# A change to a kernel

A Trainium2 kernel in Tile for eight cores. Each change is traced through the code before it is run; then its result is given, and at the end why.

## The inputs

From the reference program:

~~~python
kernel_name = 'mk_seq_postln_d2_jaxref_r8_3eb1c5'
~~~

The reference program's inputs, by name, type and shape, before any split over the cores:

~~~text
L0_attn_x: bfloat16 [16, 256, 128]
L0_attn_norm_scale: bfloat16 [128]
L0_attn_wq: bfloat16 [128, 16, 64]
L0_attn_wk: bfloat16 [128, 16, 64]
L0_attn_wv: bfloat16 [128, 16, 64]
L0_attn_w_out: bfloat16 [16, 64, 128]
L0_attn_b_out: bfloat16 [128]
L0_ffn_router_w: bfloat16 [128, 8]
L0_ffn_router_b: bfloat16 [8]
L0_ffn_sw1: bfloat16 [128, 256]
L0_ffn_sb1: bfloat16 [256]
L0_ffn_sw2: bfloat16 [256, 128]
L0_ffn_sb2: bfloat16 [128]
L0_ffn_rw1: bfloat16 [8, 128, 256]
L0_ffn_rb1: bfloat16 [8, 256]
L0_ffn_rw2: bfloat16 [8, 256, 128]
L0_ffn_rb2: bfloat16 [8, 128]
L1_attn_Wqkv: bfloat16 [384, 128]
L1_attn_Wproj: bfloat16 [128, 128]
L1_attn_bproj: bfloat16 [128]
L1_ffn_router_w: bfloat16 [8, 128]
L1_ffn_w1: bfloat16 [8, 512, 128]
L1_ffn_w2: bfloat16 [8, 128, 512]
~~~

## The kernel

This version passes the check below. Parts that the changes do not touch are left out, as marked.

~~~python
import contextlib
import random
import concourse.bass as bass
import concourse.tile as tile
from concourse import mybir
from concourse.kernels.custom_comms.operand import DstId, remote_transfer
from concourse.libnrt import PhysicalAddress, get_dma_mask_from_physical, logical_to_physical_core_id
from concourse.masks import make_identity
F32 = mybir.dt.float32
BF = mybir.dt.bfloat16
HF = mybir.dt.float16
ALU = mybir.AluOpType
ACT = mybir.ActivationFunctionType
AX = mybir.AxisListType
LAT = {
    ("P", "P"): 0, ("V", "V"): 127, ("A", "A"): 180, ("G", "G"): 110,
    ("P", "V"): 197, ("P", "A"): 197, ("P", "G"): 197,
    ("V", "P"): 160, ("V", "A"): 130, ("V", "G"): 155,
    ("A", "P"): 160, ("A", "V"): 141, ("A", "G"): 155,
    ("G", "P"): 130, ("G", "V"): 80, ("G", "A"): 100,
    ("G", "D"): 400, ("D", "D"): 700,
}
SWITCH = 1300
CONFIG = (
    474551,
    {
        "0": 24477,
        "a00": 7556,
        "a01": 7510,
        "a02": 10074,
        "a03": 36817,
        "a10": -24075,
        "a11": 7444,
        "a12": -12663,
        "a13": -37584,
        "attn_out0": 13999,
        "attn_out1": -5595,
        "check": -5750,
        "f10": 7946,
        "f11": 16917,
        "f30": 51101,
        "f31": 10169,
        "h000": -36028,
        "h001": 64854,
        "h002": 21733,
        "h010": -41752,
        "h011": -51828,
        "h012": -55087,
        "h100": 83442,
        "h101": -17944,
        "h102": 25314,
        "h103": -19658,
        "h110": 2021,
        "h111": -17572,
        "h112": -19308,
        "h113": -50032,
        "l00": 7442,
        "l01": 16455,
        "l10": -19243,
        "l11": -5870,
        "qk0": 57880,
        "qk1": 2225,
        "qk2": 23045,
        "qk3": -4715,
        "r10": -5055,
        "r11": -30662,
        "r30": -11184,
        "r31": -3441,
        "s100": -9872,
        "s101": -15599,
        "s110": -58789,
        "s111": -17201,
        "s300": 65912,
        "s301": -63629,
        "s310": -38444,
        "s311": -99328,
        "v00": -4061,
        "v01": 27778,
        "v10": -13554,
        "v11": -39502,
    },
    251.7,
)
WARM = 44
SUM0 = False
SUM1 = True
HS = 12
class Plan:
    def __init__(self, limits, ready=None, tag=""):
        self.tag, self.group = tag, 0
        self.limits, self.joint = limits, ((("H", "Y"), 7), (("Y", "M"), 6))
        self.ops, self.writer, self.readers = [], {}, {}
        self.kind, self.users = {}, {}
        self.ready = ready or {}
        self.view = {}
    def op(self, alts, r=(), w=(), ps=(), new=None, table=None, acc=None):
        if isinstance(alts, tuple):
            alts = [alts]
        i = len(self.ops)
        deps, t0 = set(), 0
        for k in list(r) + list(ps):
            if k in self.writer:
                deps.update(self.writer[k])
            t0 = max(t0, self.ready.get(k, 0))
            self.readers.setdefault(k, []).append(i)
        for k in w:
            deps.update(self.readers.get(k, ()))
            deps.update(self.writer.get(k, ()))
            self.writer[k], self.readers[k] = [i], []
        if acc:
            deps.add(self.writer[acc][0])
            self.writer[acc].append(i)
            ps = list(ps) + [acc]
        new = [] if new is None else [new] if isinstance(new, tuple) else new
        for name, cls in new:
            self.kind[name] = cls
            self.users[name] = []
            self.writer[name] = [i]
            ps = list(ps) + [name]
        for k in set(ps):
            self.users[k].append(i)
        deps.discard(i)
        self.ops.append((alts, sorted(deps), new, set(ps), table, t0, self.group))
        return i
    def simulate(self, seed, boost, lean):
        ops, n = self.ops, len(self.ops)
        rnd = random.Random(seed)
        prio = [p + boost.get(o[6], 0) + rnd.uniform(-300, 300) for p, o in zip(self.prio, ops)]
        need = [len(o[1]) for o in ops]
        live = [i for i in range(n) if not need[i]]
        fin, eng, free_at = [0] * n, [None] * n, {}
        now = {"P": 0, "V": 0, "A": 0, "G": 0, "D": 0}
        left = {k: len(u) for k, u in self.users.items()}
        pool = [(0, j) for j in range(8)]
        inuse = {c: 0 for c in self.limits}
        table, held, order = None, {}, []
        clock = Clock()
        data = [None] * n
        for _ in range(n):
            best = None
            for i in live:
                alts, deps, new, ps, tb, t0, _g = ops[i]
                if data[i] is None:
                    data[i] = [max([t0] + [fin[d] + LAT[eng[d], e] for d in deps]) for (e, c, _) in alts]
                bank_t = 0
# ... lines 146 to 151 left out
                for a, (e, c, _) in enumerate(alts):
                    st = max(data[i][a], bank_t, now[e])
                    pen = SWITCH if e == "A" and tb and table and tb != table else 0
                    key = (st + pen + a * lean, -prio[i], c)
                    if best is None or key < best[0]:
                        best = (key, i, a, st, pen)
            if best is None:
                return 1e9, None
            _, i, a, st, pen = best
            alts, deps, new, ps, tb, t0, _g = ops[i]
            e, c, fn = alts[a]
            live.remove(i)
            if e == "P":
                c = clock.run(st, c)
            eng[i], fin[i] = e, st + c + pen
            now[e] = fin[i]
            if e == "A" and tb:
# ... lines 169 to 176 left out
            for k in ps:
                left[k] -= 1
                free_at[k] = max(free_at.get(k, 0), fin[i])
                if not left[k]:
                    pool.append((free_at[k] + 200, held[k]))
                    inuse[self.kind[k]] -= 1
# ... lines 183 to 186 left out
    def solve(self, config):
        ops, n = self.ops, len(self.ops)
        self.succ = [[] for _ in range(n)]
        for i, o in enumerate(ops):
            for d in o[1]:
                self.succ[d].append(i)
        self.prio = [0] * n
        for i in reversed(range(n)):
            e, c, _ = ops[i][0][0]
            self.prio[i] = c + max((self.prio[j] + LAT[e, ops[j][0][0][0]] for j in self.succ[i]), default=0)
        return self.simulate(*config)
    def emit(self, banks, config):
        for i, a, got in self.solve(config)[1]:
            alts, _, new = self.ops[i][:3]
            for (name, _), j in zip(new, got):
                self.view[name] = banks[j]
            alts[a][2]()
def succ_done(succ, need):
    for j in succ:
        need[j] -= 1
        if not need[j]:
            yield j
class Clock:
    WINDOW, ENTRY, START = 3413.3, 3060.0, 8500.0
    def __init__(self):
        self.cols, self.streak = {1: 1e4, 2: 1e4, 3: 1e4}, {0: 0}
    def state(self, k):
        if k not in self.streak:
            prev = self.state(k - 1)
            self.streak[k] = prev + 1 if self.cols.get(k - 1, 0) >= self.ENTRY else 0
        return self.streak[k]
    def run(self, t, ns, count=True):
        k = int((t + self.START) // self.WINDOW)
        s = self.state(k)
        d = ns * (1.95 / 1.2 if s == 0 else 1.95 / 2.4 if s == 1 else 1)
        if count:
            self.cols[k] = self.cols.get(k, 0) + ns * 1.95
        return d
class Half:
    def __init__(self, tile, mode):
        self.tile, self.mode = tile, mode
    def __getitem__(self, at):
        ap = self.tile[at]
        return ap if self.mode[0] == HF else ap.bitcast(self.mode[0])
def mm(n):
    return max(27.0, n * 0.513)
def pe(n, c):
    return n * mm(c)
def dve(n, two=False, ptr=0):
    return n * (0.52 if two else 1.04) + 65 + 60 * ptr
def act(n, ptr=0, sb=False):
    return n * 0.833 + (93 if sb else 50) + 93 * ptr
def input_shard_spec():
    return {"L0_attn_x": (("core_a", "core_b", "hbm"), None, None)}
def kernel(tc, ins, outs):
    nc = tc.nc
    out = outs[0]
    ins = {k: v[tuple(slice(None) for _ in v.shape)] for k, v in ins.items()}
    V, S, G, T, SY = nc.vector, nc.scalar, nc.gpsimd, nc.tensor, nc.sync
    with (
        tc.sbuf_pool(name="wts", bufs=1) as wp,
        tc.sbuf_pool(name="act", bufs=1) as ap,
    ):
        x_sb = ap.tile([128, 2, 2, 128], BF, name="x_sb")
        SY.dma_start(out=x_sb[:], in_=ins["L0_attn_x"].rearrange("b (p t) d -> p b t d", t=2))
        wq = wp.tile([128, 1024], BF, name="wq")
        wk = wp.tile([128, 1024], BF, name="wk")
        wv = wp.tile([128, 1024], BF, name="wv")
        S.dma_start(out=wq[:], in_=ins["L0_attn_wq"].rearrange("d h e -> d (h e)"))
        nsc = wp.tile([128, 1], BF, name="nsc")
        SY.dma_start(out=nsc[:], in_=ins["L0_attn_norm_scale"].unsqueeze(1))
        SY.dma_start(out=wk[:], in_=ins["L0_attn_wk"].rearrange("d h e -> d (h e)"))
        SY.dma_start(out=wv[:], in_=ins["L0_attn_wv"].rearrange("d h e -> d (h e)"))
        wo = wp.tile([128, 8, 128], BF, name="wo")
        SY.dma_start(out=wo[:], in_=ins["L0_attn_w_out"].rearrange("h e d -> (h e) d").rearrange("(t p) d -> p t d", p=128))
        hf4 = wp.tile([128, 4], F32, name="hf4")
        G.memset(hf4[:], -0.5)
        ident = wp.tile([128, 128], BF, name="ident")
        make_identity(nc, ident[:])
        identh = wp.tile([128, 128], HF, name="identh")
        G.tensor_copy(out=identh[:], in_=ident[:])
        ident32 = wp.tile([128, 128], F32, name="ident32")
        G.tensor_copy(out=ident32[:], in_=ident[:])
        rt0 = wp.tile([128, 8], BF, name="rt0")
        SY.dma_start(out=rt0[:], in_=ins["L0_ffn_router_w"])
        w1a = wp.tile([128, 9, 256], BF, name="w1a")
        SY.dma_start(out=w1a[:, 0, :], in_=ins["L0_ffn_sw1"])
        SY.dma_start(out=w1a[:, 1:9, :], in_=ins["L0_ffn_rw1"].rearrange("e d h -> d e h"))
        w2a = wp.tile([128, 9, 2, 128], BF, name="w2a")
        SY.dma_start(out=w2a[:, 0, :, :], in_=ins["L0_ffn_sw2"].rearrange("(t p) d -> p t d", p=128))
        SY.dma_start(out=w2a[:, 1:9, :, :], in_=ins["L0_ffn_rw2"].rearrange("e (t p) d -> p e t d", p=128))
        b1b = wp.tile([128, 18], BF, name="b1b")
        SY.dma_start(out=b1b[:, 0:2], in_=ins["L0_ffn_sb1"].rearrange("(t p) -> p t", p=128), allow_slow_non_contiguous=True)
        SY.dma_start(out=b1b[:, 2:18], in_=ins["L0_ffn_rb1"].rearrange("e (t p) -> p (e t)", p=128), allow_slow_non_contiguous=True)
        one0 = wp.tile([128, 128], BF, name="one0")
        bias = wp.tile([128, 128 + 128 + 8], BF, name="bias")
        rb2 = wp.tile([128, 128], BF, name="rb2")
        V.memset(one0[:], 0.0)
        V.memset(one0[0:1, :], 1.0)
        V.memset(bias[:], 0.0)
        V.memset(rb2[:], 0.0)
        SY.dma_start(out=bias[0:1, 0:128], in_=ins["L0_attn_b_out"].unsqueeze(0))
        SY.dma_start(out=bias[0:1, 128:256], in_=ins["L1_attn_bproj"].unsqueeze(0))
        SY.dma_start(out=bias[0:1, 256:264], in_=ins["L0_ffn_router_b"].unsqueeze(0))
        SY.dma_start(out=rb2[0:8, :], in_=ins["L0_ffn_rb2"])
        SY.dma_start(out=rb2[8:9, :], in_=ins["L0_ffn_sb2"].unsqueeze(0))
        wqkvT = wp.tile([128, 384], BF, name="wqkvT")
        SY.dma_start_transpose(out=wqkvT[:], in_=ins["L1_attn_Wqkv"])
        wpT = wp.tile([128, 128], BF, name="wpT")
        SY.dma_start_transpose(out=wpT[:], in_=ins["L1_attn_Wproj"])
        rt1n = wp.tile([8, 128], BF, name="rt1n")
        SY.dma_start(out=rt1n[:], in_=ins["L1_ffn_router_w"])
        w1b = wp.tile([128, 8, 512], BF, name="w1b")
        SY.dma_start_transpose(out=w1b[:].rearrange("p e h -> p (e h)"), in_=ins["L1_ffn_w1"].rearrange("e h d -> (e h) d"))
        w2b = wp.tile([128, 4, 8, 128], BF, name="w2b")
        w2flat = ins["L1_ffn_w2"].rearrange("e d h -> (e d) h")
        for ht in range(4):
            SY.dma_start_transpose(out=w2b[:, ht, :, :].rearrange("p e d -> p (e d)"), in_=w2flat[:, ht * 128:(ht + 1) * 128])
        mode = [HF]
        def half(shape, name):
            return Half(ap.tile(shape, HF, name=name), mode)
        hT = half([128, 2, 256], "hT")
        hb = ap.tile([128, 4, 128], F32, name="hb")
        nscf = wp.tile([128, 1], F32, name="nscf")
        b1f = wp.tile([128, 18], F32, name="b1f")
        rt1 = wp.tile([128, 8], BF, name="rt1")
        wqkvP = wp.tile([128, 384], BF, name="wqkvP")
# ... lines 314 to 316 left out
        NP = 6
        pbuf = [ap.tile([128, 2, 2, 256], BF, name=f"p{i}") for i in range(NP)]
        o_sbs = [half([128, 2, 16, 64], f"o_sb{b}") for b in range(2)]
        oTs = [half([128, 8, 256], f"oT{b}") for b in range(2)]
        rza = ap.tile([128, 2, 8, 2, 2], F32, name="rza")
        off = ap.tile([128, 68], F32, name="off")
        xs = {}
        for n in (1, 2, 3):
            for b in range(2):
                xs[n, b] = (ap.tile([128, 2, 128], HF, name=f"x{n}{b}"), ap.tile([128, 256], HF, name=f"xT{n}{b}"))
        x4 = [ap.tile([128, 2, 128], BF, name=f"x4{b}") for b in range(2)]
        wt0 = half([128, 2, 2, 128], "wt0")
        qkvs = {(b, t): half([128, 400], f"qkv{b}{t}") for b in range(2) for t in range(2)}
        cache = {}
        def small(shape, name, dt=F32):
            if name not in cache:
                cache[name] = half([128] + shape, name) if dt == HF else ap.tile([128] + shape, dt, name=name)
            return cache[name]
        yss = {(b, t): small([128], f"ys{b}{t}") for b in range(2) for t in range(2)}
        accs = {(b, t): small([128], f"acc{b}{t}") for b in range(2) for t in range(2)}
        zs = [small([2, 8, 128], f"z{b}", HF) for b in range(2)]
        prs = [small([16, 16, 8], f"pr{t}", BF) for t in range(2)]
        pr2s = [small([16, 9, 16], f"pr2{t}", HF) for t in range(2)]
        g3s = [[small([2, 256], f"g3{b}{i}", BF) for i in range(8)] for b in range(2)]
        bfv = lambda ps: ps.bitcast(BF)
        every = [ap.tile([128, 8, 256], BF, name=f"every{b}") for b in range(2)]
        box, stack = {}, contextlib.ExitStack()
        A = Plan(
            {"H": 4, "Y": 2, "M": 5},
            ready={"x": 2300, "nsc": 3200, "wq": 3400, "wk": 4200, "wv": 5000, "wo": 6000},
        )
        def layernorm(P, yn, n, b, t, final=False):
            nm = f"{n}{b}{t}"
            st, mv, ve, rstd, nb = (small([w], k + nm) for k, w in (("st", 6), ("mv", 2), ("ve", 1), ("rstd", 1), ("nb", 1)))
            if yn:
                ys, yk = yss[b, t], f"ys{b}{t}"
                y = lambda: P.view[yn][:, 0:128]
                P.op(("V", 198, lambda: V.bn_stats(out=st[:], in_=y())), ps=[yn], w=["st" + nm])
                P.op(("A", 157, lambda: S.copy(out=ys[:], in_=y())), ps=[yn], w=[yk])
            else:
                ys, yk = accs[b, t], f"acc{b}{t}"
                P.op(("V", 198, lambda: V.bn_stats(out=st[:], in_=ys[:])), r=[yk], w=["st" + nm])
            P.op(("V", 75, lambda: V.bn_aggr(out=mv[:], in_=st[:])), r=["st" + nm], w=["mv" + nm])
            P.op(("V", 69, lambda: V.tensor_scalar(ve[:], mv[:, 1:2], 1e-5, None, op0=ALU.add)), r=["mv" + nm], w=["ve" + nm])
            if n == 3 and mode[0] == HF:
                j = 64 + 2 * b + t
                P.op(("V", 70, lambda: V.scalar_tensor_tensor(out=off[:, j:j + 1], in0=ve[:], scalar=1e30, in1=ve[:], op0=ALU.min, op1=ALU.not_equal)), r=["ve" + nm], w=[f"off{b}{t}"])
            P.op(("G", 505, lambda: G.tensor_tensor(out=rstd[:], in0=ve[:], in1=hf4[:, 0:1], op=ALU.pow)), r=["ve" + nm], w=["rstd" + nm])
            norm = lambda dst: V.tensor_scalar(dst, ys[:], mv[:, 0:1], rstd[:], op0=ALU.subtract, op1=ALU.mult)
            if final:
                P.op(("V", 256, lambda: norm(x4[b][:, t, :])), r=["rstd" + nm, yk], w=[f"x4{b}{t}"])
                return
            x, xT = xs[n, b]
            P.op(("V", 256, lambda: norm(x[:, t, :])), r=["rstd" + nm, yk], w=["xh" + nm])
            transp(P, x[:, t, :], xT[:, t * 128:(t + 1) * 128], "xh" + nm, "xhT" + nm, HF)
        def transp(P, src, dst, rk, wk_, dt=None):
            pn = "tp" + wk_
            dt = dt or mode[0]
            tp = lambda: P.view[pn].bitcast(dt)[:, 0:128]
            P.op(("P", 107, lambda: T.transpose(tp(), src, (identh if dt == HF else ident)[:])), r=[rk], new=(pn, "M"))
            P.op([("V", 131, lambda: V.tensor_copy(out=dst, in_=tp())), ("A", 157, lambda: S.copy(out=dst, in_=tp()))], ps=[pn], w=[wk_])
        ss, rs = small([4], "ss"), small([4], "rs")
        for t in range(4):
            junk = small([128], f"junk{t}", BF)
            xt = x_sb[:, t // 2, t % 2, :]
            if t < 2:
                A.op(("A", 293, lambda t=t, junk=junk, xt=xt: S.activation(junk[:], xt, ACT.Square, accum_out=ss[:, t:t + 1])), r=["x"], w=[f"ss{t}"], table="exp")
            else:
                A.op(("V", 260, lambda t=t, junk=junk, xt=xt: V.scalar_tensor_tensor(out=junk[:], in0=xt, scalar=1.0, in1=xt, op0=ALU.mult, op1=ALU.mult, accum_out=ss[:, t:t + 1])), r=["x"], w=[f"ss{t}"])
        A.op(("V", 71, lambda: V.tensor_scalar(ss[:], ss[:], 1.0 / 128, 1e-6, op0=ALU.mult, op1=ALU.add)), r=[f"ss{t}" for t in range(4)], w=["ss"])
        A.op(("G", 983, lambda: G.tensor_tensor(out=rs[:], in0=ss[:], in1=hf4[:], op=ALU.pow)), r=["ss"], w=["rs"])
        A.op(("V", 70, lambda: V.tensor_copy(out=nscf[:], in_=nsc[:])), r=["nsc"], w=["nscf"])
        for t in range(4):
            A.op(("V", 163, lambda t=t: V.tensor_scalar(hb[:, t, :], x_sb[:, t // 2, t % 2, :], rs[:, t:t + 1], None, op0=ALU.mult)), r=["rs"], w=[f"hb{t}"])
        def rows(P):
            for b in range(2):
                for t2 in range(2):
                    t = 2 * b + t2
                    pn = f"htp{t}"
                    P.op(("P", 262, lambda t=t, pn=pn: T.transpose(P.view[pn][:, 0:128], hb[:, t, :], ident32[:])), r=[f"hb{t}"], new=(pn, "M"))
                    P.op(("V", 258, lambda b=b, t2=t2, pn=pn: V.tensor_scalar(hT[:, b, t2 * 128:(t2 + 1) * 128], P.view[pn][:, 0:128], nscf[:], None, op0=ALU.mult)), r=["nscf"], ps=[pn], w=[f"hT{t}"])
        rows(A)
        HT = [f"hT{t}" for t in range(4)]
        def const(P, cost, fn, w):
            P.op(("G", cost, fn), w=w)
        def proj(P, hp, which):
            P.group = f"qk{hp // 2}"
            w, dst, key = {"q": (wq, qT, "wq"), "k": (wk, kT, "wk")}[which]
            pn = f"pj{which}{hp}"
            P.op(("P", mm(512), lambda: T.matmul(P.view[pn], lhsT=w[:, hp * 128:(hp + 1) * 128], rhs=hT[:].rearrange("p b t -> p (b t)"), start=True, stop=True)), r=HT + [key], new=(pn, "M"))
            d = dst[:, hp, :, :].rearrange("p b t -> p (b t)")
            P.op([("V", dve(512), lambda: V.tensor_copy(out=d, in_=P.view[pn])), ("A", act(512), lambda: S.copy(out=d, in_=P.view[pn]))], ps=[pn], w=[f"{which}{hp}"])
        def proj_v(P, b, hf, t2):
            pn = f"pv{b}{hf}{t2}"
            P.group = f"v{b}{hf}"
            P.op(("P", mm(512), lambda: T.matmul(P.view[pn], lhsT=hT[:, b, t2 * 128:(t2 + 1) * 128], rhs=wv[:, hf * 512:(hf + 1) * 512], start=True, stop=True)), r=[f"hT{2 * b + t2}", "wv"], new=(pn, "M"))
            d = v0[:, b, t2, hf * 8:(hf + 1) * 8, 0:64]
            src = lambda: P.view[pn].rearrange("p (h e) -> p h e", e=64)
            P.op([("V", dve(512), lambda: V.tensor_copy(out=d, in_=src())), ("A", act(512), lambda: S.copy(out=d, in_=src()))], ps=[pn], r=["v1s"], w=[f"v{b}{hf}{t2}"])
        def attn_pair(P, b, hp):
            sn, on = f"s{b}{hp}", f"o{b}{hp}"
            A.group = f"a{b}{hp // 2}"
            i = b * 8 + hp
            p, pk = pbuf[i % NP], f"p{i % NP}"
            def scores():
                for kt in range(2):
                    for j in range(2):
                        T.matmul(P.view[f"{sn}{j}"][:, kt * 256:(kt + 1) * 256], lhsT=kT[64 * j:64 * j + 64, hp, b, kt * 128:(kt + 1) * 128], rhs=qT[64 * j:64 * j + 64, hp, b, :], start=True, stop=True)
            def pv():
                o_ps = P.view[on][:, 0:260].rearrange("p (q j e) -> p q j e", q=2, j=2)
                for j in range(2):
                    for qt in range(2):
                        for kt in range(2):
                            T.matmul(o_ps[:, qt, j, :], lhsT=p[:, j, kt, qt * 128:(qt + 1) * 128], rhs=v0[:, b, kt, 2 * hp + j, :], start=kt == 0, stop=kt == 1)
            rz = rza[:, b, hp, :, :]
            ov = lambda: P.view[on][:, 0:260].rearrange("p (q j e) -> p q j e", q=2, j=2)
            P.op(("P", 440, scores), r=[f"q{hp}", f"k{hp}"], new=[(f"{sn}{j}", "H") for j in range(2)])
            for j in range(2):
                P.op(("A", act(512), lambda j=j: S.activation(p[:, j, :, :].rearrange("p k q -> p (k q)"), P.view[f"{sn}{j}"], ACT.Exp, scale=0.125)), ps=[f"{sn}{j}"], w=[f"{pk}{j}"], table="exp")
            P.op(("P", 330, pv), r=[pk + "0", pk + "1", f"v{b}{hp // 4}0", f"v{b}{hp // 4}1"], new=(on, "M"))
            P.op(("V", 90, lambda: V.reciprocal(out=rz, in_=ov()[:, :, :, 64])), ps=[on], w=[f"rz{b}{hp}"])
            P.op(("V", 340, lambda: V.tensor_tensor(out=o_sbs[b][:, :, 2 * hp:2 * hp + 2, :], in0=ov()[:, :, :, 0:64], in1=rz.unsqueeze(3).to_broadcast([128, 2, 2, 64]), op=ALU.mult)), r=[f"rz{b}{hp}"], ps=[on], w=[f"os{b}{hp}"])
        def attn_out(P, b):
            ov = o_sbs[b][:].rearrange("p q h e -> p q (h e)")
            oT = oTs[b]
            for c in range(4):
                pn = f"ot{b}{c}"
                def tr(c=c, pn=pn):
                    ps = P.view[pn].bitcast(mode[0]).rearrange("p (c q) -> p c q", q=256)
                    for cc in range(2):
                        for qt in range(2):
                            T.transpose(ps[:, cc, qt * 128:(qt + 1) * 128], ov[:, qt, (2 * c + cc) * 128:(2 * c + cc + 1) * 128], (identh if mode[0] == HF else ident)[:])
                src = lambda pn=pn: P.view[pn].bitcast(mode[0])[:, 0:512].rearrange("p (c q) -> p c q", q=256)
                P.op(("P", 4 * 70, tr), r=[f"os{b}{2 * c}", f"os{b}{2 * c + 1}"], new=(pn, "M"))
                P.op([("V", dve(512, True), lambda c=c, src=src: V.tensor_copy(out=oT[:, 2 * c:2 * c + 2, :], in_=src())), ("A", act(512), lambda c=c, src=src: S.copy(out=oT[:, 2 * c:2 * c + 2, :], in_=src()))], ps=[pn], w=[f"oT{b}{c}"])
            for t in range(2):
                yn = f"y0{b}{t}"
                def mmy(t=t, yn=yn):
                    y = P.view[yn][:, 0:128]
                    T.matmul(y, lhsT=ident[:], rhs=x_sb[:, b, t, :], start=True, stop=False)
                    T.matmul(y, lhsT=one0[:], rhs=bias[:, 0:128], start=False, stop=False)
                    for c in range(8):
                        T.matmul(y, lhsT=oT[:, c, t * 128:(t + 1) * 128], rhs=wo[:, c, :], start=False, stop=c == 7)
# ... lines 460 to 474 left out
        def router(P, n, b, rw, has_b, wts, wk_):
# ... lines 476 to 480 left out
            def logits():
                for t in range(2):
                    c = slice(t * 128, (t + 1) * 128)
                    T.matmul(ps()[:, t, :], lhsT=xT[:, c], rhs=rw[:], start=True, stop=not has_b)
                    if has_b:
                        T.matmul(ps()[:, t, :], lhsT=one0[:], rhs=bias[:, 256:264], start=False, stop=True)
# ... lines 487 to 489 left out
            def v(cost, fn, r, w, eng="V"):
                P.op((eng, cost, fn), r=[k + nm for k in r], w=[w + nm])
            P.op(("V", 81, lambda: V.tensor_copy(out=f["lg"][:], in_=ps())), ps=[pn], w=["lg" + nm])
            def top():
                for t in range(2):
                    V.max(out=f["m8"][:, t, :], in_=f["lg"][:, t, :])
            v(154, top, ["lg"], "m8")
            v(85, lambda: V.tensor_tensor(out=f["dl"][:], in0=f["lg"][:], in1=f["m8"][:, :, 0:1].to_broadcast([128, 2, 8]), op=ALU.subtract), ["lg", "m8"], "dl")
# ... lines 498 to 505 left out
            P.op(("V", 85, lambda: V.tensor_tensor(out=wts, in0=f["em"][:], in1=rsm[:].unsqueeze(2).to_broadcast([128, 2, 8]), op=ALU.mult)), r=["em" + nm, "rsm" + nm], w=[wk_])
        def second(P, n, b, gs, w2, wts, wk_, z, extra, extra_r, on_dve, final=False):
            nm = f"{n}{b}"
            nh = len(w2[0])
# ... lines 510 to 514 left out
                    def two(e=e, t=t, yn=yn, g=g):
                        for ht in range(nh):
                            T.matmul(P.view[yn][:, (e % 4) * 128:(e % 4 + 1) * 128], lhsT=g[ht][0][:, t * 128:(t + 1) * 128], rhs=w2[e][ht], start=ht == 0, stop=ht == nh - 1)
# ... lines 518 to 524 left out
                        P.op(("V", 258, lambda t=t, e=e, yn=yn, acc=acc, src=src: V.scalar_tensor_tensor(out=acc, in0=P.view[yn][:, (e % 4) * 128:(e % 4 + 1) * 128], scalar=wts[:, t, e:e + 1], in1=src, op0=ALU.mult, op1=ALU.add)), r=[wk_, f"acc{b}{t}" if e else f"xh{nm}{t}", f"yq{nm}{e}{t}"], ps=[yn], w=[f"acc{b}{t}"])
                    elif e % 4 == 3:
                        gr = e // 4
                        P.op(("V", 602, lambda t=t, gr=gr, yn=yn: V.tensor_tensor(out=z[:, t, 4 * gr:4 * gr + 4, :], in0=P.view[yn].rearrange("p (e d) -> p e d", e=4), in1=wts[:, t, 4 * gr:4 * gr + 4].unsqueeze(2).to_broadcast([128, 4, 128]), op=ALU.mult)), r=[wk_], ps=[yn], w=[f"z{b}{gr}{t}"])
            def finish():
                P.group = "f" + nm
                for t in range(2):
                    yn = f"y{nm}{t}"
                    if on_dve:
                        rk = extra_r(t)
                        if rk:
                            P.op(("P", pe(len(rk), 128), lambda t=t, yn=yn: extra(P.view[yn][:, 0:128], t, True)), r=rk, new=(yn, "M"))
                            P.op(("V", 198, lambda t=t, yn=yn: V.tensor_tensor(out=accs[b, t][:], in0=P.view[yn][:, 0:128], in1=accs[b, t][:], op=ALU.add)), r=[f"acc{b}{t}"], ps=[yn], w=[f"acc{b}{t}"])
                        layernorm(P, None, n + 1, b, t, final)
                        continue
                    def mix(t=t, yn=yn):
                        y = P.view[yn][:, 0:128]
                        T.matmul(y, lhsT=identh[:], rhs=xs[n, b][0][:, t, :], start=True, stop=False)
                        extra(y, t)
                        for e in range(8):
                            T.matmul(y, lhsT=ident[:], rhs=z[:, t, e, :], start=False, stop=e == 7)
                    P.op(("P", pe(9 + len(extra_r(t)), 128), mix), r=[f"xh{nm}{t}", f"z{b}0{t}", f"z{b}1{t}"] + extra_r(t), new=(yn, "M"))
                    layernorm(P, yn, n + 1, b, t, final)
            return step, finish
        g0 = [small([18, 256], f"g0{b}", HF) for b in range(2)]
        wTs = [small([256], f"wT{b}", HF) for b in range(2)]
        def l0_router(P, b):
            router(P, 1, b, rt0, True, wt0[:, b, :, 0:8], f"wt0{b}")
        def l0_hidden(P, b, e):
            xT, g, pn = xs[1, b][1], g0[b], f"h1{b}{e}"
            P.group = f"h0{b}{e // 3}"
            def h1():
                for i in range(2):
                    T.matmul(P.view[pn][:, i * 256:(i + 1) * 256], lhsT=w1a[:, e, i * 128:(i + 1) * 128], rhs=xT[:], start=True, stop=True)
            P.op(("P", pe(2, 256), h1), r=[f"xhT1{b}{t}" for t in range(2)], new=(pn, "H"))
            for i in range(2):
                u = 2 * e + i
                P.op(("A", act(256, 1), lambda u=u, i=i: S.activation(g[:, u, :], P.view[pn][:, i * 256:(i + 1) * 256], ACT.Gelu, bias=b1f[:, u:u + 1])), ps=[pn], w=[f"g0{b}{u}"], table="gelu")
        def l0_ffn(P, b, first=0):
            g, wT = g0[b], wTs[b]
            if not first:
                l0_router(P, b)
            def extra(y, t, alone=False):
                T.matmul(y, lhsT=wT[:, t * 128:(t + 1) * 128], rhs=rb2[:], start=alone, stop=False)
                for ht in range(2):
                    T.matmul(y, lhsT=g[:, ht, t * 128:(t + 1) * 128], rhs=w2a[:, 0, ht, :], start=False, stop=alone and ht == 1)
            step, finish = second(P, 1, b, lambda e, ht: (g[:, 2 + 2 * e + ht, :], f"g0{b}{2 + 2 * e + ht}"), [[w2a[:, 1 + e, ht, :] for ht in range(2)] for e in range(8)], wt0[:, b, :, 0:8], f"wt0{b}", zs[b], extra, lambda t: [f"wT{b}{t}", f"g0{b}0", f"g0{b}1"], SUM0)
            for e in range(9):
# ... lines 573 to 579 left out
        def l1_ffn(P, b):
            xT = xs[3, b][1]
            wts = small([2, 8], f"wts1{b}")
            wk_ = f"wts1{b}"
            z = zs[b]
            router(P, 3, b, rt1, False, wts[:], wk_)
            gk = {}
            step, finish = second(P, 3, b, lambda e, ht: (gk[e, ht // 2][:, ht % 2, :], f"g3{b}{(2 * e + ht // 2) % 8}"), [[w2b[:, ht, e, :] for ht in range(4)] for e in range(8)], wts, wk_, z, lambda y, t: None, lambda t: [], SUM1, final=True)
            for e in range(8):
                P.group = f"h1{b}{e // 2}"
                for h2 in range(2):
                    pn = f"h3{b}{e}{h2}"
                    def h1(e=e, h2=h2, pn=pn):
                        for i in range(2):
                            ht = 2 * h2 + i
                            T.matmul(P.view[pn][:, i * 256:(i + 1) * 256], lhsT=w1b[:, e, ht * 128:(ht + 1) * 128], rhs=xT[:], start=True, stop=True)
                    i3 = (2 * e + h2) % 8
                    g = g3s[b][i3]
                    gk[e, h2] = g
                    P.op(("P", pe(2, 256), h1), r=[f"xhT3{b}{t}" for t in range(2)], new=(pn, "H"))
                    P.op(("A", act(512), lambda g=g, pn=pn: S.activation(g[:].rearrange("p i q -> p (i q)"), P.view[pn], ACT.Gelu)), ps=[pn], w=[f"g3{b}{i3}"], table="gelu")
                step(e)
            finish()
        def l1_attn(P, b):
            for t in range(2):
                nm = f"{b}{t}"
                P.group = "l" + nm
                c = slice(t * 128, (t + 1) * 128)
                qkv = qkvs[b, t]
                qn, sn, on, yn = "qk" + nm, "sc" + nm, "o1" + nm, "y2" + nm
                P.op(("P", mm(384), lambda c=c, qn=qn: T.matmul(P.view[qn][:, 0:384], lhsT=xs[2, b][1][:, c], rhs=wqkvP[:], start=True, stop=True)), r=["xhT2" + nm, "wqkvP"], new=(qn, "M"))
                P.op(("A", act(384), lambda qkv=qkv, qn=qn: S.copy(out=qkv[:, 0:384], in_=P.view[qn][:, 0:384])), r=["qkvo"], ps=[qn], w=["qkv" + nm])
                q = qkv[:, 0:128].rearrange("p (h c) -> p h c", c=8)
                k = qkv[:, 128:256].rearrange("p (h c) -> p h c", c=8)
                vv = qkv[:, 256:400].rearrange("p (c h) -> p c h", h=16)
                pr = prs[t]
                mx, dl, p, rz = small([16], "mx" + nm), small([16, 16], "dl1" + nm), small([16, 16], "pa" + nm, HF), small([16], "rzb" + nm)
                pr2 = pr2s[t]
                o_sb, oT = small([128], "o1s" + nm, HF), small([128], "o1T" + nm, HF)
                for (e, h0, h1, cost) in (("V", 0, HS, dve(HS * 128, True)), ("G", HS, 16, (16 - HS) * 128 * 1.95 + 80)):
                    E = V if e == "V" else G
                    n = h1 - h0
                    P.op((e, cost, lambda E=E, pr=pr, q=q, k=k, h0=h0, h1=h1, n=n: E.tensor_tensor(out=pr[:, h0:h1], in0=q[:, h0:h1].unsqueeze(2).to_broadcast([128, n, 16, 8]), in1=k.unsqueeze(1).to_broadcast([128, n, 16, 8]), op=ALU.mult)), r=["qkv" + nm], w=[f"pr{e}{t}"])
                sc = lambda sn=sn: P.view[sn][:, 0:256]
                def dot(pr=pr, sc=sc):
                    for d in range(8):
                        T.matmul(sc(), lhsT=ident[:], rhs=pr[:, :, :, d].rearrange("p h g -> p (h g)"), start=d == 0, stop=d == 7)
                P.op(("P", pe(8, 256), dot), r=[f"prV{t}", f"prG{t}"], new=(sn, "M"))
                sc3 = lambda sc=sc: sc().rearrange("p (h g) -> p h g", g=16)
                P.op(("V", 331, lambda mx=mx, sc3=sc3: V.tensor_reduce(out=mx[:], in_=sc3(), axis=AX.X, op=ALU.max)), ps=[sn], w=["mx" + nm])
                P.op(("V", 335, lambda mx=mx, dl=dl, sc3=sc3: V.tensor_tensor(out=dl[:], in0=sc3(), in1=mx[:].unsqueeze(2).to_broadcast([128, 16, 16]), op=ALU.subtract)), r=["mx" + nm], ps=[sn], w=["dl1" + nm])
                P.op(("A", 307, lambda p=p, dl=dl: S.activation(p[:], dl[:], ACT.Exp, scale=0.125)), r=["dl1" + nm], w=["pa" + nm], table="exp")
                for (e, h0, h1, cost) in (("V", 0, HS, dve(HS * 144, True)), ("G", HS, 16, (16 - HS) * 144 * 1.95 + 80)):
                    E = V if e == "V" else G
                    n = h1 - h0
                    P.op((e, cost, lambda E=E, pr2=pr2, p=p, vv=vv, h0=h0, h1=h1, n=n: E.tensor_tensor(out=pr2[:, h0:h1], in0=p[:, h0:h1].unsqueeze(2).to_broadcast([128, n, 9, 16]), in1=vv.unsqueeze(1).to_broadcast([128, n, 9, 16]), op=ALU.mult)), r=["pa" + nm, "qkv" + nm], w=[f"pr2{e}{t}"])
                def wsum(pr2=pr2, on=on):
                    for g in range(16):
                        T.matmul(P.view[on][:, 0:144], lhsT=ident[:], rhs=pr2[:, :, :, g].rearrange("p h c -> p (h c)"), start=g == 0, stop=g == 15)
                P.op(("P", pe(16, 144), wsum), r=[f"pr2V{t}", f"pr2G{t}"], new=(on, "M"))
                o3 = lambda on=on: P.view[on][:, 0:144].rearrange("p (h c) -> p h c", c=9)
                P.op(("V", 165, lambda rz=rz, o3=o3: V.reciprocal(out=rz[:], in_=o3()[:, :, 8])), ps=[on], w=["rzb" + nm])
                P.op(("V", 202, lambda rz=rz, o3=o3, o_sb=o_sb: V.tensor_tensor(out=o_sb[:].rearrange("p (h c) -> p h c", c=8), in0=o3()[:, :, 0:8], in1=rz[:].unsqueeze(2).to_broadcast([128, 16, 8]), op=ALU.mult)), r=["rzb" + nm], ps=[on], w=["o1s" + nm])
                transp(P, o_sb[:], oT[:], "o1s" + nm, "o1T" + nm)
                def outp(t=t, yn=yn, oT=oT):
                    y = P.view[yn][:, 0:128]
                    T.matmul(y, lhsT=identh[:], rhs=xs[2, b][0][:, t, :], start=True, stop=False)
                    T.matmul(y, lhsT=one0[:], rhs=bias[:, 128:256], start=False, stop=False)
                    T.matmul(y, lhsT=oT[:], rhs=wpT[:], start=False, stop=True)
                P.op(("P", pe(3, 128), outp), r=["o1T" + nm, "xh2" + nm], new=(yn, "M"))
                layernorm(P, yn, 3, b, t)
        def wperm():
            wsrc = wqkvT[:].rearrange("p (h x c) -> p x h c", h=16, x=3)
            G.tensor_copy(out=wqkvP[:, 0:256].rearrange("p (x h c) -> p x h c", x=2, c=8), in_=wsrc[:, 0:2, :, :])
            G.tensor_copy(out=wqkvP[:, 256:384].rearrange("p (c h) -> p h c", c=8), in_=wsrc[:, 2, :, :])
        def router1():
            T.transpose(bfv(A.view["r1"])[:, 0:8], rt1n[:], ident[0:8, 0:8])
        A.ready.update({"rt1n": 18000, "wqkvT": 18000, "b1b": 18000})
        A.op(("G", 900, wperm), r=["wqkvT"], w=["wqkvP"])
        A.op(("P", 60, router1), r=["rt1n"], new=("r1", "M"))
        A.op(("V", 70, lambda: V.tensor_copy(out=rt1[:], in_=bfv(A.view["r1"])[:, 0:8])), ps=["r1"], w=["rt1"])
        A.op(("V", 80, lambda: V.tensor_copy(out=b1f[:], in_=b1b[:])), r=["b1b"], w=["b1f"])
        def enter():
            for b in range(2):
                G.memset(every[b][:, 0, 0:1], 0.0)
            box["cc"] = stack.enter_context(tc.collective(replica_groups=[list(range(8))], shared_outs=[x[:] for x in every], sems=2))
        A.ready["loaded"] = 28000
        A.op(("G", 200, enter), r=["loaded"], w=["cc"])
        def memsets():
            for b in range(2):
                G.memset(every[b][:], 0.0)
            fixed()
        def fixed():
            G.memset(wt0[:], 0.0)
            G.memset(wt0[:, :, :, 8:9], 1.0)
            for b in range(2):
                for t in range(2):
                    G.memset(qkvs[b, t][:, 384:400], 1.0)
        A.op(("G", 3000, memsets), r=["rs"], w=["wt0s"])
        def rest(P):
            for i, (part, b) in enumerate(((attn_out, 0), (attn_out, 1), (l0_ffn, 0), (l0_ffn, 1), (l1_attn, 0), (l1_attn, 1), (l1_ffn, 0), (l1_ffn, 1))):
                P.group = part.__name__ + str(b)
                part(P, b)
        rest(A)
        A.group = "check"
        clip, bad = small([64], "clip"), small([1], "bad", BF)
        flag = ap.tile([1, 1], mybir.dt.int32, name="flag")
        ones = wp.tile([128, 1], BF, name="ones")
        rzf = rza[:].rearrange("p b h q j -> p (b h q j)")
        A.op(("G", 40, lambda: G.memset(ones[:], 1.0)), r=["rs"], w=["ones"])
        A.op(("V", 132, lambda: V.tensor_scalar(clip[:], rzf, 1e-25, 1e25, op0=ALU.max, op1=ALU.min)), r=[f"rz{b}{h}" for b in range(2) for h in range(8)], w=["clip"])
        A.op(("V", 132, lambda: V.tensor_tensor(out=off[:, 0:64], in0=clip[:], in1=rzf, op=ALU.not_equal)), r=["clip"], w=["off"])
        A.op(("V", 132, lambda: V.tensor_reduce(out=bad[:], in_=off[:], axis=AX.X, op=ALU.max)), r=["off"] + [f"off{b}{t}" for b in range(2) for t in range(2)], w=["bad"])
        A.op(("P", 30, lambda: T.matmul(A.view["bad"][0:1, 0:1], lhsT=bad[:], rhs=ones[:], start=True, stop=True)), r=["bad", "ones"], new=("bad", "M"))
        A.op(("V", 67, lambda: V.tensor_copy(out=flag[:], in_=A.view["bad"][0:1, 0:1])), ps=["bad"], w=["flag"])
        def emit(P, config=(0, {}, 0)):
            with tc.manual_schedule(), tc.psum_pool(name="ps", bufs=1) as psp:
                P.emit([psp.tile([128, 512], F32, name=f"bank{i}")[:] for i in range(8)], config)
        def fallback():
            mode[0] = BF
            F = Plan(A.limits)
# ... lines 701 to 713 left out
            with tc.psum_pool(name="psf", bufs=2) as pf, tc.sbuf_pool(name="sbf", bufs=2) as sf:
                for b in range(2):
                    of = o_sbs[b][:].rearrange("p q h e -> p (q h e)")
                    with tc.For_i(0, 8) as hp:
                        qc, kc = sf.tile([128, 256], BF, name="qc"), sf.tile([128, 256], BF, name="kc")
                        vc, oc = sf.tile([128, 2, 130], BF, name="vc"), sf.tile([128, 2, 128], BF, name="oc")
# ... lines 720 to 723 left out
                        for j in range(2):
                            for qt in range(2):
                                r = slice(64 * j, 64 * j + 64)
                                sc = pf.tile([128, 256], F32, name="sc")
                                T.matmul(sc[:], lhsT=qc[r, qt * 128:(qt + 1) * 128], rhs=kc[r, :], start=True, stop=True)
                                m = sf.tile([128, 1], F32, name="m")
                                V.tensor_reduce(out=m[:], in_=sc[:], axis=AX.X, op=ALU.max)
                                V.tensor_scalar(m[:], m[:], -0.125, None, op0=ALU.mult)
                                p = sf.tile([128, 256], BF, name="p")
                                S.activation(p[:], sc[:], ACT.Exp, scale=0.125, bias=m[:])
                                pt = pf.tile([128, 2, 128], BF, name="pt")
                                pT = sf.tile([128, 2, 128], BF, name="pT")
# ... lines 736 to 738 left out
                                o = pf.tile([128, 65], F32, name="o")
                                for kt in range(2):
                                    T.matmul(o[:], lhsT=pT[:, kt, :], rhs=vc[:, kt, 65 * j:65 * j + 65], start=kt == 0, stop=kt == 1)
                                rz = sf.tile([128, 1], F32, name="rz")
# ... lines 743 to 746 left out
            F = Plan(A.limits)
            rest(F)
            emit(F)
        with tc.psum_pool(name="psw", bufs=1) as pw:
            idle = pw.tile([128, 128], F32, name="idle")
# ... lines 752 to 785 left out
~~~

## The check

Each version is built for the chip and then run in the instruction-level simulator with its race detector on. The run must end, and the outputs must be finite and agree with the reference within bounds. A version can fail by a data race, a semaphore race, a deadlock, NaN or inf, wrong values, a read of memory that it has not written, or a refusal by the build. The simulator fills memory that was never written with NaN and refuses most reads of bytes that still belong to an earlier tile. Tile gives a tile its slot at its first write; tiles of one tag take their slots in the order in which the code first writes them, while other ready work may be reordered; a deadlock over slots is found when the kernel is built. The race detector takes semaphore waits and drains, with what follows from them, as order. Queue order serves between TensorE's matmuls and transposes, except in the row-tile case below; on another engine it does not order a compute instruction's write after an earlier compute instruction's read, whatever the distance. It also counts as data races, when nothing orders them, two engines on one PSUM bank and 32-partition quadrant, reads included; two matmuls from different row tiles of one tiling mode into one bank and quadrant; and two Pool instructions in which different Q7 cores both read or both write the same 16 partitions, the cores being counted from each operand's start partition. A wait on an engine's compute instruction covers its earlier compute instructions. Most reads of SBUF or PSUM bytes last written under another tensor's name are refused, padding included.

## Change 1, to the kernel above

~~~diff
--- before.py
+++ after.py
@@ -22,64 +22,64 @@
 }
 SWITCH = 1300
 CONFIG = (
-    474551,
+    843556,
     {
-        "0": 24477,
-        "a00": 7556,
-        "a01": 7510,
-        "a02": 10074,
-        "a03": 36817,
-        "a10": -24075,
-        "a11": 7444,
+        "0": 21437,
+        "a00": 9161,
+        "a01": 9237,
+        "a02": 12451,
+        "a03": 31966,
+        "a10": -25151,
+        "a11": 8856,
         "a12": -12663,
-        "a13": -37584,
-        "attn_out0": 13999,
-        "attn_out1": -5595,
-        "check": -5750,
-        "f10": 7946,
-        "f11": 16917,
-        "f30": 51101,
-        "f31": 10169,
-        "h000": -36028,
-        "h001": 64854,
-        "h002": 21733,
-        "h010": -41752,
-        "h011": -51828,
+        "a13": -36216,
+        "attn_out0": 21596,
+        "attn_out1": -6097,
+        "check": -4165,
+        "f10": 24075,
+        "f11": 19373,
+        "f30": 48777,
+        "f31": 7616,
+        "h000": -37373,
+        "h001": 71020,
+        "h002": 25428,
+        "h010": -39403,
+        "h011": -52508,
         "h012": -55087,
-        "h100": 83442,
-        "h101": -17944,
-        "h102": 25314,
-        "h103": -19658,
-        "h110": 2021,
+        "h100": 85971,
+        "h101": -16649,
+        "h102": 38005,
+        "h103": -24877,
+        "h110": 1692,
         "h111": -17572,
-        "h112": -19308,
-        "h113": -50032,
-        "l00": 7442,
-        "l01": 16455,
-        "l10": -19243,
-        "l11": -5870,
-        "qk0": 57880,
-        "qk1": 2225,
-        "qk2": 23045,
-        "qk3": -4715,
-        "r10": -5055,
-        "r11": -30662,
-        "r30": -11184,
-        "r31": -3441,
-        "s100": -9872,
-        "s101": -15599,
-        "s110": -58789,
-        "s111": -17201,
-        "s300": 65912,
-        "s301": -63629,
-        "s310": -38444,
-        "s311": -99328,
-        "v00": -4061,
-        "v01": 27778,
-        "v10": -13554,
-        "v11": -39502,
+        "h112": -19652,
+        "h113": -52050,
+        "l00": 2458,
+        "l01": 4096,
+        "l10": -25447,
+        "l11": -3204,
+        "qk0": 58788,
+        "qk1": 2531,
+        "qk2": 28027,
+        "qk3": -7518,
+        "r10": -5467,
+        "r11": -32430,
+        "r30": -10616,
+        "r31": -1878,
+        "s100": -13625,
+        "s101": -14818,
+        "s110": -78251,
+        "s111": -19146,
+        "s300": 68881,
+        "s301": -50147,
+        "s310": -43288,
+        "s311": -104292,
+        "v00": -1426,
+        "v01": 28249,
+        "v10": -12849,
+        "v11": -48886,
     },
-    251.7,
+    158.3,
 )
 WARM = 44
 SUM0 = False
@@ -263,6 +263,8 @@
         G.memset(hf4[:], -0.5)
         ident = wp.tile([128, 128], BF, name="ident")
         make_identity(nc, ident[:])
+        nident = wp.tile([128, 128], BF, name="nident")
+        G.tensor_scalar(nident[:], ident[:], -1.0, None, op0=ALU.mult)
         identh = wp.tile([128, 128], HF, name="identh")
         G.tensor_copy(out=identh[:], in_=ident[:])
         ident32 = wp.tile([128, 128], F32, name="ident32")
@@ -342,12 +344,12 @@
         every = [ap.tile([128, 8, 256], BF, name=f"every{b}") for b in range(2)]
         box, stack = {}, contextlib.ExitStack()
         A = Plan(
-            {"H": 4, "Y": 2, "M": 5},
+            {"H": 4, "Y": 4, "M": 4},
             ready={"x": 2300, "nsc": 3200, "wq": 3400, "wk": 4200, "wv": 5000, "wo": 6000},
         )
         def layernorm(P, yn, n, b, t, final=False):
             nm = f"{n}{b}{t}"
-            st, mv, ve, rstd, nb = (small([w], k + nm) for k, w in (("st", 6), ("mv", 2), ("ve", 1), ("rstd", 1), ("nb", 1)))
+            st, mv, rstd, nb = (small([w], k + nm) for k, w in (("st", 6), ("mv", 2), ("rstd", 1), ("nb", 1)))
             if yn:
                 ys, yk = yss[b, t], f"ys{b}{t}"
                 y = lambda: P.view[yn][:, 0:128]
@@ -357,17 +359,17 @@
                 ys, yk = accs[b, t], f"acc{b}{t}"
                 P.op(("V", 198, lambda: V.bn_stats(out=st[:], in_=ys[:])), r=[yk], w=["st" + nm])
             P.op(("V", 75, lambda: V.bn_aggr(out=mv[:], in_=st[:])), r=["st" + nm], w=["mv" + nm])
-            P.op(("V", 69, lambda: V.tensor_scalar(ve[:], mv[:, 1:2], 1e-5, None, op0=ALU.add)), r=["mv" + nm], w=["ve" + nm])
             if n == 3 and mode[0] == HF:
                 j = 64 + 2 * b + t
-                P.op(("V", 70, lambda: V.scalar_tensor_tensor(out=off[:, j:j + 1], in0=ve[:], scalar=1e30, in1=ve[:], op0=ALU.min, op1=ALU.not_equal)), r=["ve" + nm], w=[f"off{b}{t}"])
-            P.op(("G", 505, lambda: G.tensor_tensor(out=rstd[:], in0=ve[:], in1=hf4[:, 0:1], op=ALU.pow)), r=["ve" + nm], w=["rstd" + nm])
+                P.op(("V", 70, lambda: V.scalar_tensor_tensor(out=off[:, j:j + 1], in0=mv[:, 1:2], scalar=1e30, in1=mv[:, 1:2], op0=ALU.min, op1=ALU.not_equal)), r=["mv" + nm], w=[f"off{b}{t}"])
+            P.op(("G", 505, lambda: G.tensor_scalar(rstd[:], mv[:, 1:2], 1e-5, -0.5, op0=ALU.add, op1=ALU.pow)), r=["mv" + nm], w=["rstd" + nm])
+            P.op([("G", 100, lambda: G.scalar_tensor_tensor(out=nb[:], in0=mv[:, 0:1], scalar=-1.0, in1=rstd[:], op0=ALU.mult, op1=ALU.mult))], r=["rstd" + nm], w=["nb" + nm])
             norm = lambda dst: V.tensor_scalar(dst, ys[:], mv[:, 0:1], rstd[:], op0=ALU.subtract, op1=ALU.mult)
+            norma = lambda dst: S.activation(dst, ys[:], ACT.Identity, scale=rstd[:], bias=nb[:])
+            x, xT = xs[n, b] if not final else (x4[b], None)
+            P.op([("V", 256, lambda: norm(x[:, t, :])), ("A", 300, lambda: norma(x[:, t, :]))], r=["rstd" + nm, "nb" + nm, yk], w=["xh" + nm])
             if final:
-                P.op(("V", 256, lambda: norm(x4[b][:, t, :])), r=["rstd" + nm, yk], w=[f"x4{b}{t}"])
                 return
-            x, xT = xs[n, b]
-            P.op(("V", 256, lambda: norm(x[:, t, :])), r=["rstd" + nm, yk], w=["xh" + nm])
             transp(P, x[:, t, :], xT[:, t * 128:(t + 1) * 128], "xh" + nm, "xhT" + nm, HF)
         def transp(P, src, dst, rk, wk_, dt=None):
             pn = "tp" + wk_
@@ -613,7 +615,7 @@
                 k = qkv[:, 128:256].rearrange("p (h c) -> p h c", c=8)
                 vv = qkv[:, 256:400].rearrange("p (c h) -> p c h", h=16)
                 pr = prs[t]
-                mx, dl, p, rz = small([16], "mx" + nm), small([16, 16], "dl1" + nm), small([16, 16], "pa" + nm, HF), small([16], "rzb" + nm)
+                mx, p, rz = small([16], "mx" + nm, BF), small([16, 16], "pa" + nm, HF), small([16], "rzb" + nm)
                 pr2 = pr2s[t]
                 o_sb, oT = small([128], "o1s" + nm, HF), small([128], "o1T" + nm, HF)
                 for (e, h0, h1, cost) in (("V", 0, HS, dve(HS * 128, True)), ("G", HS, 16, (16 - HS) * 128 * 1.95 + 80)):
@@ -627,8 +629,8 @@
                 P.op(("P", pe(8, 256), dot), r=[f"prV{t}", f"prG{t}"], new=(sn, "M"))
                 sc3 = lambda sc=sc: sc().rearrange("p (h g) -> p h g", g=16)
                 P.op(("V", 331, lambda mx=mx, sc3=sc3: V.tensor_reduce(out=mx[:], in_=sc3(), axis=AX.X, op=ALU.max)), ps=[sn], w=["mx" + nm])
-                P.op(("V", 335, lambda mx=mx, dl=dl, sc3=sc3: V.tensor_tensor(out=dl[:], in0=sc3(), in1=mx[:].unsqueeze(2).to_broadcast([128, 16, 16]), op=ALU.subtract)), r=["mx" + nm], ps=[sn], w=["dl1" + nm])
-                P.op(("A", 307, lambda p=p, dl=dl: S.activation(p[:], dl[:], ACT.Exp, scale=0.125)), r=["dl1" + nm], w=["pa" + nm], table="exp")
+                P.op(("P", mm(256), lambda mx=mx, sc=sc: T.matmul(sc(), lhsT=nident[:], rhs=mx[:].unsqueeze(2).to_broadcast([128, 16, 16]), start=False, stop=True, skip_group_check=True)), r=["mx" + nm], acc=sn)
+                P.op(("A", act(256), lambda p=p, sc=sc: S.activation(p[:].rearrange("p h g -> p (h g)"), sc(), ACT.Exp, scale=0.125)), ps=[sn], w=["pa" + nm], table="exp")
                 for (e, h0, h1, cost) in (("V", 0, HS, dve(HS * 144, True)), ("G", HS, 16, (16 - HS) * 144 * 1.95 + 80)):
                     E = V if e == "V" else G
                     n = h1 - h0
~~~

### Trace

1. The hunks, in order.
- CONFIG: new seed, boosts and lean. Only the emission order, the engine choices and the assignment of banks of plan `A` move.
- `nident`: new [128,128] BF tile in `wp`, 256 bytes per partition, written by Pool.
- Limits: `"Y": 2, "M": 5` become `"Y": 4, "M": 4`; `H` stays 4. `fallback` uses them too, through `A.limits`.
- `layernorm`: `ve` goes (4 bytes per name). `off` reads `mv[:, 1:2]`, `rstd` comes from one Pool `tensor_scalar`, and `nb` is now written and read.
- Normalisation: VectorE or ScalarE alternatives. The final one is written through `x = x4[b]`, and its key changes from `x4bt` to `xh4bt`.
- `l1_attn`: `dl` goes, 1024 bytes for each of four names. `mx` becomes BF. The subtraction becomes a matmul into bank `sn`, and Exp reads `sn`.

2. CONFIG. A different order can only choose among ops whose `need` has reached zero, because `live` starts with those and is extended through successors. Keys such as "h103" are only looked up by `boost.get(o[6], 0)`, so a stale key is harmless. If no op can be placed, `simulate` returns `1e9, None`, and `emit` would fail at `[1]` being None. Part of `simulate` is left out, so step 4 examines this only through the printed limits.

3. `nident`. `make_identity(nc, ident[:])` precedes `G.tensor_scalar(nident[:], ident[:], -1.0, None, op0=ALU.mult)`, so `ident` is written under its own name first. Both operands start at partition 0, so core k works on partitions 16k to 16k+15 of each. BF in SBUF is ordinary Pool work. Off-diagonal entries become -0.0, which adds nothing to finite products. The tile is written before `emit` begins. Space falls overall: 256 bytes come and about 4 KiB of `dl1` go.

4. Bank limits. Eight banks exist. The joint caps are H+Y ≤ 7 and Y+M ≤ 6. With H=4 and M=4 all eight are held and no Y fits; with Y=4, H is at most 3 and M at most 2. Can a class be starved for ever?
- An M bank is freed by its evacuating V or A ops. For `sn` these are the reduce, the matmul and Exp, none of which needs a new bank.
- An H bank of attention is freed by Exp into `pbuf`; its ring of six waits for `pv`, which needs an M bank, and M banks drain by themselves.
- An H bank of the L1 FFN is freed by Gelu into `g3s`, a ring of eight per batch. With e=0, h2=0 the slot is 0; with e=4, h2=0 it is `(2*4+0) % 8` = 0 again, so that Gelu waits for `two` of e=0, which needs a Y bank.
- Four Y banks equal the two batches times two t, so the wider cap eases this case.

A stuck arrangement would need H filled with later experts while Y is held by groups waiting for earlier ones. The printed lines do not force that; the filter itself is left out. No failure follows.

5. `rstd`. `G.tensor_scalar(rstd[:], mv[:, 1:2], 1e-5, -0.5, op0=ALU.add, op1=ALU.pow)` computes (var+1e-5)^-0.5, which the old pair computed. `mv` is F32 in SBUF, written by `bn_aggr`; `r=["mv" + nm]` orders it and Tile supplies the semaphore. `pow` on Pool was already used as a `tensor_tensor` operator; the Trainium skill does not say that the scalar form is excluded.

6. `nb`. `G.scalar_tensor_tensor(out=nb[:], in0=mv[:, 0:1], scalar=-1.0, in1=rstd[:], op0=ALU.mult, op1=ALU.mult)` gives -mean·rstd. Its neighbour on Pool wrote `rstd`. The Trainium skill warns that consecutive Pool instructions are no barrier between Q7 cores; here every operand starts at partition 0, so each core reads its own partitions, and the dependence on `rstd` is tracked besides. Whether the builder offers this form on Pool is not shown; nothing printed forbids it, and its operands are all F32 SBUF.

7. `off`. `min(var, 1e30) != var` replaces the same test on var+1e-5. A finite ordinary variance gives 0 both ways and inf gives 1. The write key `off{b}{t}` is unchanged, so `bad` still waits for it.

8. Normalisation. `norma` is Identity(rstd·ys + nb) = (ys-mean)·rstd, equal to `norm` up to rounding. Scale and bias are [128,1] F32 pointers, which ACTIVATE takes. Identity sits in the filler functions of the sets, so omitting `table` is consistent. `r` holds both `rstd` and `nb`, so the plan places either alternative after both. The conditional parses as `x, xT = (xs[n, b] if not final else (x4[b], None))`, and `return` precedes the use of `xT`. Each call of `layernorm` has its own closure, so `x`, `t` and `nb` are not rebound.

9. Who reads `x4`? The key `x4bt` has no printed reader. Plan readers of it could only be in lines left out. Because `fallback` reruns `rest` and rewrites `x4`, a consumer naturally follows both; Tile tracks the tile itself, whatever the plan's key. Nothing printed contradicts this.

10. `mx` in BF. `V.tensor_reduce(out=mx[:] ... op=ALU.max)` into BF might meet the low-precision refusal. The passing code already has `small([1], "bad", BF)` reduced by max from F32 `off`; a maximum accumulates no rounding. `small` with BF yields a plain tile, so `mx[:]` does not switch type in fallback. Rounding the row maximum shifts every g of a head alike, and the constant column of `vv` gives the denominator from the same `p`, so the shift cancels.

11. The added matmul. For b=0, t=0, `dot` writes `sc00` with start at d=0 and stop at d=7. The bits for columns 0:256 are set in all four quadrants. The next matmul uses `start=False`, so it adds: -I·mx broadcast over g gives s-mx at column 16h+g, matching "p (h g)". Could another group's start clear the bits in between? `acc=sn` puts the op in `users[sn]`, and Exp has `ps=[sn]`, so the bank goes back only after Exp. `skip_group_check=True` covers addition after a stop.

12. Shapes and dtypes there: `nident` BF, `mx` BF, rhs [128,16,16] with a zero inner step, 256 columns; output [128,256] F32, 1024 bytes in one bank. The ranks differ but the element counts agree; a moving operand may have several free dims. A refusal over rank is possible but unsupported.

13. Collision in bank `sn`. The reduce on VectorE reads it; the matmul has `r=["mx" + nm]`, so it starts after the reduce has completed. Exp's `ps=[sn]` takes `writer[sn]`, which holds `dot` and, by `self.writer[acc].append(i)`, the matmul. PE, DVE, PE and ACT are thus strictly chained, as in b=1, t=1.

14. Exp. Input `sc()` is 256 F32 from PSUM and output `p` is 256 elements in HF, or BF in fallback. The removed `dl` has no remaining printed reader. Arguments exceed zero only by the BF rounding of `mx` times 0.125, far from HF overflow for ordinary scores.

15. Weighing. No certain fault was found. The riskiest access is the `start=False` matmul into `sn` after VectorE has read it; `acc=sn` with `r=["mx" + nm]` closes it. Remaining doubt lies in builder acceptance of the Pool forms and the 3-D rhs, and in the unseen bank filter. A pass is expected.

Verdict before the run: it passes the check (chance of passing: 80 in 100).

### Result

The version was refused by the build.

~~~text
AssertionError: tensor_scalar on nc.gpsimd: op0=add and op1=pow must each be one of bypass, add, subtract, mult, max, min, is_equal, is_gt, is_ge, is_le, is_lt, the Pool engine's TENSOR_SCALAR op set (neuron-cc: NCC_IXCG966 "Instruction engine check failed (Pool)"; a bit-vector op pair is a Vector-engine-only form there, NCC_IBIR766). not_equal and the bit-vector ops run on nc.vector.tensor_scalar; divide, pow, mod and abs_max on neither engine's tensor_scalar
~~~

## Trying a fix

The message refuses a `tensor_scalar` on `nc.gpsimd` with `op0=add` and `op1=pow`: Pool's set there lacks `pow`, and neither engine's `tensor_scalar` has it. The change's `rstd` line issues exactly that pair with 1e-5 and -0.5. Before it, VectorE added 1e-5 into `ve` and Pool raised that by `G.tensor_tensor(... op=ALU.pow)` against `hf4`, as `rs` still does. Step 5 took the tensor form as leave for the scalar one. The repair can supply the sum by a listed op and the power by the tensor form. Both can stay on Pool, with the sum held in `rstd`, so `ve` and its VectorE op stay gone. The next Pool line, `nb`, rests on another form that nothing printed shows on Pool; VectorE accepts it in the `junk` line, so it moves there.

~~~diff
--- before.py
+++ after.py
@@ -363,6 +363,6 @@
                 j = 64 + 2 * b + t
                 P.op(("V", 70, lambda: V.scalar_tensor_tensor(out=off[:, j:j + 1], in0=mv[:, 1:2], scalar=1e30, in1=mv[:, 1:2], op0=ALU.min, op1=ALU.not_equal)), r=["mv" + nm], w=[f"off{b}{t}"])
-            P.op(("G", 505, lambda: G.tensor_scalar(rstd[:], mv[:, 1:2], 1e-5, -0.5, op0=ALU.add, op1=ALU.pow)), r=["mv" + nm], w=["rstd" + nm])
-            P.op([("G", 100, lambda: G.scalar_tensor_tensor(out=nb[:], in0=mv[:, 0:1], scalar=-1.0, in1=rstd[:], op0=ALU.mult, op1=ALU.mult))], r=["rstd" + nm], w=["nb" + nm])
+            P.op(("G", 605, lambda: (G.tensor_scalar(rstd[:], mv[:, 1:2], 1e-5, None, op0=ALU.add), G.tensor_tensor(out=rstd[:], in0=rstd[:], in1=hf4[:, 0:1], op=ALU.pow))), r=["mv" + nm], w=["rstd" + nm])
+            P.op(("V", 70, lambda: V.scalar_tensor_tensor(out=nb[:], in0=mv[:, 0:1], scalar=-1.0, in1=rstd[:], op0=ALU.mult, op1=ALU.mult)), r=["rstd" + nm], w=["nb" + nm])
             norm = lambda dst: V.tensor_scalar(dst, ys[:], mv[:, 0:1], rstd[:], op0=ALU.subtract, op1=ALU.mult)
             norma = lambda dst: S.activation(dst, ys[:], ACT.Identity, scale=rstd[:], bias=nb[:])
~~~

Pool now adds by a listed op and takes the power by the tensor form that passed before. The two instructions share one plan op, work on the same partitions, and Tile tracks the bytes of `rstd` between them; no tile is added. VectorE writes `nb` in a form already printed for it. The new costs move the planned order. What the refusal may have hidden is the broadcast matmul into `sn`, the bank limits or the renamed `x4` key; those weigh most. Chance of passing: 77 in 100.

The patched version passed the check.

The run confirms that the sum by a listed operator and the power by `tensor_tensor` build and pass; the patched version was not run on a chip. The patch cures the fault for the check. It gives up the fused single instruction and `nb` on Pool. That move was not tested alone, so nothing shows that it was needed. The add could also have gone to VectorE, with `ve` kept, as before the change.

## Why change 1 failed

The deciding rule comes from the message: each operator of a Pool `tensor_scalar` has to be in that instruction's own listed set. Legality belongs to the instruction together with its operators, so no ordering or data is involved. Before the change these lines were protected because `pow` appeared only as a `tensor_tensor` operator, outside this rule, and the `tensor_scalar` beside it only added.

On a chip. The build refuses this version, so no program exists and nothing reaches a chip.

The trace in hindsight. Step 5 rested on "`pow` on Pool was already used as a `tensor_tensor` operator". That takes legality in one instruction for legality in another, and closes on the absence of a rule. The printed code offered a warning: every earlier `pow` is a `tensor_tensor` against the tile `hf4`, filled with -0.5 by a memset. A constant tile where an immediate would do, beside a separate `add`, suggests that the fused form was unavailable; it does not state the operator set.

Step 6 likewise let `G.scalar_tensor_tensor` pass because "nothing printed forbids it". In the patched version that line runs on VectorE, so its pass does not show whether Pool would accept the old form.

Step 9 overreached with "a consumer naturally follows both": the consumer of `x4` is not printed. Step 15 named the `start=False` matmul as riskiest; the message does not concern it, and the patched version passes with it unchanged. The same step listed builder acceptance of the Pool forms as a doubt, which is where the fault lay, but still expected a pass.

To carry over. When a change fuses two instructions, here one on VectorE and one on Pool, into one Pool `tensor_scalar`, check both operators against that instruction's own set; `pow` accepted by Pool `tensor_tensor` does not make it legal there.
